# A change to a kernel

A Trainium2 kernel in raw Bass. Each change is traced through the code before it is run; then its result is given, and at the end why.

## The inputs

From the reference program:

~~~python
kernel_name = 'mk_flamingo_gated_d1_seqx_r4_7e499d'
~~~

The reference program's inputs, by name, type and shape:

~~~text
x: float32 [16, 128, 512]
ctx_2048: float32 [16, 128, 512]
g_xattn: float32 [1]
g_ffn: float32 [1]
L0_xattn_gamma: float32 []
L0_ffn_down_w: float32 [512, 256]
L0_ffn_down_b: float32 [256]
L0_ffn_up_w: float32 [256, 512]
L0_ffn_up_b: float32 [512]
L0_ffn_router_w: float32 [512, 8]
L0_ffn_router_b: float32 [8]
L0_ffn_shared_w1: float32 [256, 256]
L0_ffn_shared_b1: float32 [256]
L0_ffn_shared_w2: float32 [256, 256]
L0_ffn_shared_b2: float32 [256]
L0_ffn_core_w: float32 [512, 512]
L0_ffn_core_b: float32 [512]
L0_ffn_e0_w1: float32 [256, 256]
L0_ffn_e0_b1: float32 [256]
L0_ffn_e0_w2: float32 [256, 256]
L0_ffn_e0_b2: float32 [256]
L0_ffn_e1_w1: float32 [256, 512]
L0_ffn_e1_b1: float32 [512]
L0_ffn_e1_w2: float32 [512, 256]
L0_ffn_e1_b2: float32 [256]
L0_ffn_e2_w1: float32 [256, 768]
L0_ffn_e2_b1: float32 [768]
L0_ffn_e2_w2: float32 [768, 256]
L0_ffn_e2_b2: float32 [256]
L0_ffn_e3_w1: float32 [256, 1024]
L0_ffn_e3_b1: float32 [1024]
L0_ffn_e3_w2: float32 [1024, 256]
L0_ffn_e3_b2: float32 [256]
L0_ffn_e4_w1: float32 [256, 256]
L0_ffn_e4_b1: float32 [256]
L0_ffn_e4_w2: float32 [256, 256]
L0_ffn_e4_b2: float32 [256]
L0_ffn_e5_w1: float32 [256, 512]
L0_ffn_e5_b1: float32 [512]
L0_ffn_e5_w2: float32 [512, 256]
L0_ffn_e5_b2: float32 [256]
L0_ffn_e6_w1: float32 [256, 768]
L0_ffn_e6_b1: float32 [768]
L0_ffn_e6_w2: float32 [768, 256]
L0_ffn_e6_b2: float32 [256]
L0_ffn_e7_w1: float32 [256, 1024]
L0_ffn_e7_b1: float32 [1024]
L0_ffn_e7_w2: float32 [1024, 256]
L0_ffn_e7_b2: float32 [256]
~~~

## The kernel

This version passes the check below. Parts that the changes do not touch are left out, as marked.

~~~python
from contextlib import ExitStack
import numpy as np
import concourse.bass as bass
from concourse import mybir
F32 = mybir.dt.float32
F16 = mybir.dt.float16
U32 = mybir.dt.uint32
I32 = mybir.dt.int32
ALU = mybir.AluOpType
ACT = mybir.ActivationFunctionType
AX = mybir.AxisListType
P = 128
B, D, L = 16, 128, 512
NH, DH = 8, 16
QUADS = NH // 2
LB = L // P
# ... lines 17 to 19 left out
E = len(HID)
LAT = 256
# ... lines 22 to 39 left out
G4 = 4
NG = B // G4
BLK = 256
ROWS = B * D
REGION = ROWS + BLK
DUMP = E * REGION
HALVES = [1 if t <= 4 else 2 for t in TILES[:E]]
HBASE = [sum(HALVES[:e]) for e in range(E)]
NJ = (2 * ROWS // BLK + E - 1) * 2 - HALVES.count(1)
K2_LT, K2_ONE, K2_J, K2_H, K2_BASE, K2_PACK = 0, 64, 128, 192, 200, 208
# ... lines 50 to 52 left out
META = 16
ROW = 2 * LAT + 2 * META
class Tally:
    def __init__(self, sem, step=1):
        self.sem, self.step, self.value, self.at = sem, step, 0, {}
    def plan(self, *key, n=1):
        self.value += self.step * n
        self.at[key] = self.value
# ... lines 61 to 64 left out
    def wait(self, tally, *key, apart=False):
        if key not in tally.at:
            assert self.turn is None and key[0] < 0
            return
        v = tally.at[key]
        if self.turn is not None:
            later = (key[0] + self.period,) + key[1:]
            v = v + self.turn * (tally.at[later] - v)
            if apart or self.apart:
                v = self.eng.to_reg(v)
                self.eng.wait_ge(self.setup.sem, self.setup.value)
        self.eng.wait_ge(tally.sem, v)
# ... lines 77 to 107 left out
def constants():
# ... lines 109 to 123 left out
    low = np.arange(P)[:, None] < np.arange(P)[None, :]
# ... lines 125 to 134 left out
def program(nc, x, ctx_kv, gx, gf, gamma, wall, bcol, b2, rw, rb, upb, coreb, const, ones, out):
    x1s = nc.dram_tensor("x1_rows", [B, P, L], F32, kind="Internal").ap()
    us = nc.dram_tensor("u_rows", [B, P, L], F32, kind="Internal").ap()
    sq = nc.dram_tensor("q_scratch", [B, P, PARTS, L], F16, kind="Internal").ap()
    sk = nc.dram_tensor("k_scratch", [B, P, PARTS, L], F16, kind="Internal").ap()
# ... lines 140 to 143 left out
        sem = lambda n: whole.enter_context(nc.semaphore(n))
# ... lines 145 to 168 left out
def attention(nc, c, keep, sb, ps, sem, x, ctx_kv, gx, gf, gamma, wall, const, ones, x1s, us, sq, sk, sd):
    cst, whi, wlo, gate = keep["cst"], keep["whi"], keep["wlo"], keep["gate"]
    ident = cst[:, K_ID:K_ID + P]
    A = lambda n, s, d=F32: sb(n, s, d, c)
# ... lines 173 to 179 left out
        own = [A(f"{n}{i}", [P, 2, QUADS // 2, L], F16) for n in ("QS", "KS")]
# ... lines 181 to 186 left out
    QS, KS, VT = zip(*pair)
# ... lines 188 to 204 left out
    T = lambda n, step=1: Tally(sem(n), step)
# ... lines 206 to 214 left out
    t_max, t_dve, t_pool = T("dve_max"), T("dve_small"), T("pool")
    t_cst.plan("all")
    t_lead, t_lead_k = T("dve_lead"), T("act_lead")
    for what in ("veps", "qf", "qh", "ql"):
# ... lines 219 to 315 left out
    def sync(sp, tail):
        def stack(ck, b, g, side):
            scr, dst, stored = ((sq, QS[b % 2], t_sq), (sk, KS[b % 2], t_sk))[side]
            ck.wait(stored, b)
            ck.wait(t_ring, b - 2, "st", 4 * g + 3, 3)
            for a in range(2):
                src = scr[ck.index(b)].rearrange("(n a g d) r q -> g a (d r) n q", a=2, g=2, d=DH)[g, a]
                sp.dma_start(dst[HALF * a:HALF * a + K_QK, g, :, :], src).then_inc(t_stk[g][b % 2].sem, 16)
# ... lines 324 to 337 left out
        def load_weights(ck, n):
            ck.wait(t_pool, n - 2, "wlo")
            sp.dma_start(wst[n % 2], wall[:, bass.ds(ck.index(n) * WCH, WCH)]).then_inc(t_wl[n % 2].sem, 16)
        def body(ck, w):
            b, t, s = w + 1, w - 2, w - 3
            if w < 0:
                load_x(ck, 0)
                for dst, src in ((gate[:, 0:1], gx.partition_broadcast(P)),
                                 (gate[:, 1:2], gf.partition_broadcast(P))):
                    sp.dma_start(dst, src).then_inc(t_gates.sem, 16)
# ... lines 348 to 376 left out
            elif b < B:
                for side in (1, 0):
                    scr, hl, high, t_, last = ((sq, qhl, 0, t_sq, "ql"), (sk, khl, 1, t_sk, "kl"))[side]
                    ck.wait(t_pool, b, last)
# ... lines 381 to 422 left out
        over_windows(sp, body, tail, apart=True)
    def tensor(pe, tail):
# ... lines 425 to 429 left out
        def body(ck, w):
            if w < 0:
                return
            for kind, b, *rest in pe_jobs(w):
# ... lines 434 to 444 left out
                elif kind == "st":
                    s, j = rest
                    g, lb = s // 4, s % 4
# ... lines 448 to 456 left out
                elif kind == "pv":
                    s, half = rest
                    g, lb = s // 4, s % 4
# ... lines 460 to 478 left out
                else:
# ... lines 480 to 484 left out
                    for n in range(2):
                        lb = 2 * a + n
# ... lines 487 to 489 left out
    def scalar(act, tail):
        act.dma_start(ct[0], ctx_kv[0]).then_inc(t_c[0].sem, 16)
        act.wait_ge(t_c[0].sem, t_c[0].at[0,])
        act.copy(khl[0][:, 1, :], ct[0]).then_inc(t_lead_k.sem, 1)
# ... lines 494 to 507 left out
        def value_sums(ck, b, s):
            ck.wait(t_pv, b, s)
            ck.wait(t_pool, b - 1, "nb")
            ck.wait(t_ds, b - 1)
            act.copy(U[s // 4][:, :], pv[:, :]).then_inc(t_ev.sem, 1)
        def body(ck, w):
# ... lines 514 to 516 left out
            for kind, b, *rest in pe_jobs(w):
# ... lines 518 to 526 left out
                bank = ring[place[key] % 3]
                ck.wait(t_ring, *key)
                if kind == "st":
# ... lines 530 to 532 left out
                    act.activation(Pb[4 * (s % 2) + j][:, :], bank[:, :], ACT.Exp).then_inc(t_use.sem, 1)
# ... lines 534 to 539 left out
                elif kind == "m":
                    g, = rest
                    ck.wait(t_m[g], b - 1)
                    act.mul(mrow[g][:, :], bank[0:16, 0:P], -1.0).then_inc(t_use.sem, 1)
# ... lines 544 to 610 left out
    def gpsimd(pool, tail):
        pool.memset(minus_half[:, :], -0.5).then_inc(t_vt.sem, 1)
        def job(ck, b, what):
# ... lines 614 to 623 left out
            elif what == "num":
                ck.wait(t_pool, b, "nb")
# ... lines 626 to 738 left out
    def free_sums(eng):
        eng.wait_ge(t_pool.sem, t_pool.at[B - 1, "nb"])
# ... lines 741 to 751 left out
def ffn(nc, c, keep, sb, ps, sem, ends, x1s, us, bcol, b2, rw, rb, upb, coreb, const, out):
    cst, whi, wlo, gate = keep["cst"], keep["whi"], keep["wlo"], keep["gate"]
    ident = cst[:, K_ID:K_ID + P]
    A = lambda n, s, d=F32: sb(n, s, d, c)
    X, XA, u = keep["X"], keep["XA"], keep["u"]
    gsc = nc.dram_tensor("g_rows", [DUMP + BLK, ROW // 2], F32, kind="Internal").ap()
    ysum = nc.dram_tensor("y_sums", [2 * (ROWS + BLK), LAT], F32, kind="Internal").ap()
    by_token = ysum.rearrange("(t p s) c -> p t s c", p=P, s=2)
    xbs = nc.dram_tensor("xb_rows", [B, P, L], F32, kind="Internal").ap()
    uh, ul = A("uh", [P, LB, L], F16), A("ul", [P, LB, L], F16)
    bc, b2s, rws, rbb, tb, lp, gb, zs, Z = (keep[n] for n in ("bc", "b2s", "rws", "rbb", "tb", "lp", "gb", "zs", "Z"))
    uf = A("uf", [P, LB, L])
    gbs = u[:, :, :].rearrange("p t q -> p (t q)").bitcast(F16)
    gbh, gbl = (gbs[:, k * NT * 32:(k + 1) * NT * 32].rearrange("p (n c) -> p n c", c=32) for k in range(2))
    gf_, gh, gl = A("gf", [P, 2, L]), A("gh", [P, 2, L], F16), A("gl", [P, 2, L], F16)
    lg, pe_, pp, t8, t8i = A("lg", [P, G4, E]), A("pexp", [P, G4, E]), A("pp", [P, G4, E]), A("top", [P, G4, 8]), A("topi", [P, G4, 8], U32)
    red = A("red", [P, 8, G4])
    ef, m1, m2 = A("ef", [P, 2, G4]), A("m1", [P, G4, E]), A("m2", [P, G4, E])
    Gp, ident16 = A("Gp", [P, G4, 32 * STACK]), A("id16", [P, P], F16)[:, :]
    ms, csum, carry = A("msum", [P, G4, E], F16), A("csum", [P, E]), A("carry", [P, NG + 1, E], F16)
    cs2, tabs, GT = A("cst2", [P, NCONST2]), A("tabs", [P, 8 * sum(HALVES)]), [A(f"GT{i}", [32 * STACK, L], F16) for i in range(2)]
    Zs = Z[:, :].bitcast(F16)[0:32 * STACK, 0:LAT]
    lower, everyone = (cs2[:, n:n + P // 2].bitcast(F16) for n in (K2_LT, K2_ONE))
    rk, pk, slf = A("rk", [P, G4, E]), A("pk", [P, 2, G4, E]), A("slf", [P, 2, G4])
    Ga, Gb = pk[:, 0], pk[:, 1]
    slots, gat = A("slots", [P, NG, 2, G4], U32), A("gat", [P, 2, G4])
    nf, nz, ni, nb = A("nf", [P, E]), A("nz", [P, E], I32), A("ni", [P, E], I32), A("nb", [P, E], I32)
    hc = A("hc", [P, 4, 16])
    ro, wo, bo, eo = (A(n, [P, NJ], I32) for n in ("ro", "wo", "bo", "eo"))
    bcur = A("bcur", [P, 2, 8])
    meta = [A(f"meta{i}", [P, 2, META]) for i in range(4)]
    gcur, to = A("gcur", [P, 4, 2]), A("to", [P, 2, 2], U32)
    tmp = [v[:, :, :].rearrange("p k q -> p (k q)") for v in (uh, ul)]
    wide_, wide2 = (v.bitcast(F32)[:, 0:NJ * E].rearrange("p (j e) -> p j e", e=E) for v in tmp)
    tr = tmp[0].bitcast(F32)[:, NJ * E:NJ * (E + 3)].rearrange("p (n j) -> p n j", n=3)
    ti = tmp[1].bitcast(I32)[:, NJ * E:NJ * (E + 6)].rearrange("p (n j) -> p n j", n=6)
    row_of = lambda r, i: rows[i] if i < 2 or r else firsts[i - 2]
    sah = [b2s[:, :].bitcast(F16), A("sah1", [P, L], F16)[:, :]]
    sal = [A(f"sal{i}", [P, L], F16)[:, :] for i in range(2)]
    rows = [A(f"rows{i}", [P, ROW // 2])[:, :].bitcast(F16) for i in range(2)]
    guh, gul = A("guh", [P, LB, L], F16), A("gul", [P, LB, L], F16)
    XB = A("XB", [P, G4, L])
    ysb = [A(f"ysb{i}", [P, 2, LAT]) for i in range(2)]
    acc = A("acc", [P, B, LAT])
    quarter = lambda r: acc[:, G4 * r:G4 * r + G4, :].rearrange("p t c -> p (t c)").bitcast(F16)
# ... lines 797 to 806 left out
    lane = lambda n: acc[:, 2 * (n % 8):2 * (n % 8) + 2, :]
    blank = flat(u)[:, 0:ROW].rearrange("p (a c) -> p a c", a=2)
    xl = [uf[:, k, :] for k in range(LB)] + [gf_[:, 0, :], gf_[:, 1, :], flat(gh).bitcast(F32), flat(gl).bitcast(F32)]
    xl += [XA[:, k, :] for k in range(G4)]
    oh, ol = ([flat(v)[:, i * 1024:(i + 1) * 1024].rearrange("p (k q) -> p k q", k=2) for i in range(2)] for v in (uh, ul))
    Y = [ps(f"Y{i}", [P, G4, LAT], c) for i in range(2)]
    EH = [ps(f"EH{i}", [P, 2, L], c) for i in range(2)]
    H = [EH[i // 2][:, i % 2, :] for i in range(4)]
    N = [Y[i // 2][:, 2 * (i % 2):2 * (i % 2) + 2, :].rearrange("p t q -> p (t q)") for i in range(4)]
    RT = [Y[1][:, 2 * i:2 * i + 2, :].rearrange("p t q -> p (t q)").bitcast(F16) for i in range(2)]
    EY = [Y[1][:, 2 * i:2 * i + 2, :] for i in range(2)]
    T = lambda n, step=1: Tally(sem(n), step)
# ... lines 819 to 824 left out
    t_pe, t_act, t_dve, t_pool = T("f_pe"), T("f_act"), T("f_dve"), T("f_pool")
    t_sc = [T(f"scatter_out{i}", 16) for i in range(G4)]
    t_sf = [T(f"first_scatter_out{i}", 16) for i in range(2, G4)]
    scattered = lambda r, i: t_sf[i - 2] if r == 0 and i >= 2 else t_sc[i]
    t_zr = T("zero_rows", 16)
    t_gt = [T(f"block_in{i}", 16) for i in range(4)]
    t_mt = [T(f"meta_in{i}", 16) for i in range(4)]
    t_ad = [T(f"y_added{i}", 16) for i in range(2)]
    t_as, t_dz = T("sums_out", 16), T("dump_zero", 16)
    t_dz.plan("all", n=B + 2)
    t_al = [T(f"sums_in{n}", 16) for n in range(8)]
# ... lines 836 to 847 stand in the diff
        cur = lambda ops: [(r, *o) for o in ops if r < NG]
        old = lambda ops: [(r - 1, *o) for o in ops if r > 0]
        if r == 0:
# ... lines 851 to 857 stand in the diff
        last = r == NG - 1
        older = lambda ops: [(r - 2, *o) for o in ops if r > 1]
        if engine == "pe":
            ahead = cur(four("uT")) + older([("y", 1)]) + old([("a", 0), ("a", 1)]) + \
                cur([("lg", 0), ("lt", 0), ("h", 0), ("h", 1), ("rk", 0)] + ([("tot", 0)] if last else [])) + \
                (old([("y", 0)]) + cur(four("rt")) + old([("core", 0)]) if last else old([("y", 0), ("core", 0)]) + cur(four("rt"))) + \
                cur([("gt", 0)]) + old([("core", 1), ("core", 2)])
            if last:
                return ahead + old([("y", 1)]) + cur([("a", 0), ("a", 1)]) + old([("core", 3)]) + cur([("y", 0), ("y", 1)])
# ... lines 867 to 885 stand in the diff
        for o in [o for r in BODIES for o in seq(name, r)]:
            if o[1] != "sc":
                tally.plan(*o)
    for r in range(NG):
        t_xx[r % 2].plan(r)
        t_uu[r % 2].plan(r)
        for t in range(G4):
            scattered(r, t).plan(r, t, n=2)
        if r < NG - 1:
            t_xs.plan(r, n=G4)
    early = {(0, "uT", k): k for k in range(LB)}
    early |= {(0, "lg", 0): 0, (0, "lt", 0): 1, (0, "h", 0): 2, (0, "h", 1): 3}
    moved = {(t_act, (0, "lg", 0)): (t_dve, (0, "lpc", 0))}
    for o in [(r, *o) for r in range(NG) for o in (("sah", 0), ("sah", 1), ("pexp", 1), ("e2", 0))]:
# ... lines 900 to 906 stand in the diff
        moved[t_act, (0, "uh", k)] = t_pool, (0, "uhp", k)
    ring = []
    for o in [o for r in BODIES for o in seq("pe", r) if o not in early]:
        if o[1] in ("uT", "lg", "lt", "h", "a", "gt", "core", "rk", "tot"):
            ring.append(o)
    place = {o: n for n, o in enumerate(ring)}
    bank = lambda *o: N[early[o]] if o in early else H[place[o] % 4]
    t_ah, t_sum = T("f_high"), T("f_sum")
    for j in range(NJ):
# ... lines 916 to 924 left out
    t_dve.plan("E", NJ - 1, "y")
    for j in range(NJ + 1):
        if j < NJ:
# ... lines 928 to 932 left out
    for j in range(NJ):
# ... lines 934 to 937 left out
    C_ORDER = list(range(12, 16)) + list(range(12))
    FIN, TURN = "fin", "ot"
    C_STEPS = [(TURN, 0), (TURN, 1)]
    for n in range(B):
        C_STEPS += [(FIN, n)] + ([(TURN, n + 2)] if n + 2 < B else [])
    for i in range(G4):
        t_pe.plan(NG - 1, "core", i)
        t_dve.plan(NG - 1, "core", i)
    sum_of = lambda n: t_sum if n < G4 else t_pool
# ... lines 947 to 953 stand in the diff
        else:
            t_dve.plan("C", n, FIN)
            t_o.plan("C", n)
    token = lambda n: Y[n % 4 // 2][:, 2 * (n % 2), :].rearrange("p (k q) -> p k q", k=2)
    piece = lambda v, n: v[n // G4 % 2][:, :, n % G4 * P:(n % G4 + 1) * P]
    where = {t: (xl[n], n) for n, t in enumerate(C_ORDER[4:])}
    for n, t in enumerate(C_ORDER[4:]):
        t_xl[n].plan(t)
    def summands(n):
        one, two = (lane(n)[:, k, :] for k in range(2))
        return one, one, two
    t_z, t_zd, t_zp = T("f_z"), T("f_zd"), T("f_zp")
    def wait(eng, tally, *key):
        tally, key = moved.get((tally, key), (tally, key))
        if key in tally.at:
            eng.wait_ge(tally.sem, tally.at[key])
        else:
            assert key[0] in (-1, NG) or key[0] == "C" and key[1] < 0, key
    def sync(sp):
# ... lines 973 to 1000 left out
        def spare_zeros():
            for lane_ in range(2):
                sp.dma_start(by_token[:, B:B + 2, lane_, :], zrow.unsqueeze(1).broadcast_to([P, 2, LAT])).then_inc(t_dz.sem, 16)
        def zeros_out(ck, w):
            sp.dma_start(by_token[:, ck.index(w), 1, :], zrow).then_inc(t_dz.sem, 16)
        def tables_in():
            for dst, src in ((b2s[:, :], b2), (rws[:, :, :], rw), (tb[:, :], upb.partition_broadcast(P)),
                             (lp[:, :], coreb.partition_broadcast(P)),
                             (rbb[:, :, :], rb.unsqueeze(0).broadcast_to([G4, E]).partition_broadcast(P))):
                sp.dma_start(dst, src).then_inc(t_in.sem, 16)
        def rest():
            last_x1, last_u = ends["late"]["sync"]
            load_u(2)
            last_u()
            last_x1()
            load_u(3)
            def sums(r):
                wait(sp, t_act, r, "acc", 1)
# ... lines 1019 to 1028 stand in the diff
            for r in range(NG - 1):
                if 1 <= r < NG - 2:
                    load_x(r + 1)
                if r == NG - 2:
                    sp.wait_ge(t_zd.sem, 10)
                    sp.dma_start(blocks(gsc[DUMP:DUMP + BLK, :]), blank).then_inc(t_zr.sem, 16)
                for t in range(G4):
                    if r == 0 and t == 1:
# ... lines 1037 to 1046 left out
            def all_rows_out():
# ... lines 1048 to 1051 left out
                sp.wait_ge(t_zr.sem, 16 * (E + 1))
            place_of = lambda j: sp.value_load(ro[0:1, j:j + 1], min_val=0, max_val=DUMP)
            def load(j, at):
                if j >= 4:
                    wait(sp, t_pe, "E", j - 4, "h", 1)
                sp.dma_start_transpose(gT[j % 4], gsc[bass.ds(at, BLK), 0:LAT].bitcast(F16)).then_inc(t_gt[j % 4].sem, 16)
# ... lines 1058 to 1060 left out
                sp.dma_start(meta[j % 4][:, :, :], blocks(gsc[bass.ds(at, BLK), LAT:LAT + META])).then_inc(t_mt[j % 4].sem, 16)
# ... lines 1062 to 1072 left out
            wait(sp, t_pe, NG - 1, "a", 1)
            xloads = C_ORDER[4:12]
            for j in range(NJ - 3):
                load(j + 3, place_of(j + 3))
                if j == 4:
                    load_x(NG - 1)
                if j >= 3 and j % 3 == 0 and xloads:
                    t = xloads.pop(0)
# ... lines 1081 to 1092 stand in the diff
            for n, t in enumerate(C_ORDER):
                wait(sp, t_dve, "C", n, FIN)
                sp.dma_start(out[t], XB[:, t - 12, :] if t >= 12 else where[t][0]).then_inc(t_o.sem, 16)
                if n + 8 < B:
                    load_sums(n + 8)
            sp.wait_ge(t_o.sem, t_o.value)
        return {"zeros": zeros_out, "spare zeros": spare_zeros, "column table": column_in, "tables": tables_in, (B - 1, "column"): in_15, (B, "loads"): in_16, B + 1: before_17}, rest
    def tensor(pe):
        def three(dst, wc, mh, ml, first, last, swap=False, skip=False):
            for n, (a, b) in enumerate(((whi, mh), (wlo, mh), (whi, ml))):
                l, r = (b, a[:, wc]) if swap else (a[:, wc], b)
                m = pe.matmul(dst, l, r, start=first and n == 0, stop=last and n == 2, skip_group_check=skip)
# ... lines 1105 to 1111 left out
            return m
        def bank_free(o):
            if place[o] >= 4:
                read_out(*ring[place[o] - 4])
        def read_out(q, name, i):
            if True:
                if name == "lt":
# ... lines 1119 to 1126 stand in the diff
                    wait(pe, t_dve, q, "gtl", 0)
                else:
                    wait(pe, t_act, q, name, i)
        def do(r, name, i):
            if (r, name, i) in place:
                bank_free((r, name, i))
                dst = bank(r, name, i)
            elif (r, name, i) in early:
                dst = bank(r, name, i)
                if name != "uT":
                    wait(pe, t_act, 0, "uT", early[0, name, i])
            if name == "uT":
                if i == 0:
                    wait(pe, t_uu[r % 2], r)
                for t in range(G4):
                    m = pe.transpose(dst[:, t * P:t * P + P], ub[r][:, t, i * P:i * P + P], ident)
            elif name == "lg":
                for k in range(LB):
                    wait(pe, t_act, r, "uT", k)
                    m = pe.matmul(dst[32 * k:32 * k + 32, :], rws[:, k, :], uf[:, k, :], start=True, stop=True)
            elif name == "lt":
                wait(pe, t_act, r, "lg", 0)
                for t in range(G4):
                    m = pe.transpose(dst[:, t * P:t * P + P], lp[:, t * P:t * P + P], ident)
            elif name == "h":
                for k in range(LB):
                    if i == 0:
                        wait(pe, t_act, r, "uh", k)
                        wait(pe, t_dve, r, "ul", k)
                    c0 = C_DOWN + k * LAT + i * P
                    m = three(dst, slice(c0, c0 + P), uh[:, k, :], ul[:, k, :], k == 0, k == LB - 1)
                    if r and i == 0 and k == 1:
                        do(r, "lt", 0)
            elif name == "a":
                if i == 0:
                    for k in range(2):
                        wait(pe, t_pool, r, "gh", k)
                        wait(pe, t_dve, r, "gl", k)
                for k in range(2):
                    c0 = C_W1 + (FIRST[E] + i) * LAT + k * P
                    m = three(dst, slice(c0, c0 + P), gh[:, k, :], gl[:, k, :], k == 0, k == 1)
            elif name == "rt":
                for k in range(2 if i == 0 else 0):
                    wait(pe, t_pool, r, "gh", k)
                    wait(pe, t_dve, r, "gl", k)
# ... lines 1172 to 1175 left out
                for n, g_ in enumerate((gh, gl)):
# ... lines 1177 to 1179 left out
            elif name == "rk":
                wait(pe, t_dve, r, "r", "ms")
                pe.matmul(dst[:, 0:G4 * E], lower, ms[:, :, :].rearrange("p t e -> p (t e)"), start=True, stop=False, skip_group_check=True)
                for t in range(G4 - 1):
                    m = pe.matmul(dst[:, (t + 1) * E:G4 * E].rearrange("p (t e) -> p t e", e=E), everyone,
                                  ms[:, t, :].unsqueeze(1).broadcast_to([P, G4 - 1 - t, E]),
                                  start=False, stop=False, skip_group_check=True)
# ... lines 1187 to 1194 stand in the diff
                    m = pe.transpose(dst[0:32 * STACK, t * P:t * P + P], Gp[:, t, :], ident)
            elif name == "y":
                if i == 0:
                    if r == 0:
                        pe.wait_ge(t_z.sem, 8)
                    wait(pe, t_act, r - 1, "acc", 1)
                else:
                    wait(pe, t_dve, r, "gtl", 0)
                wait(pe, t_pool, r, "sah", i)
                wait(pe, t_dve, r, "sal", i)
                for t in range(G4):
                    dst = Y[0][:, t, :]
                    c0 = C_W2 + (FIRST[E] + i) * LAT
                    cols = slice(t * P, t * P + P)
                    m = three(dst, slice(c0, c0 + LAT), sah[i][:, cols], sal[i][:, cols], i == 0 and t % 2 == 0, False, swap=True, skip=True)
                    if i == 1:
                        m = pe.matmul(dst, GT[r % 2][:, t * P:t * P + P], Zs, start=False, stop=True, skip_group_check=True)
            elif name == "core":
                m = core(r, i, dst)
            m.then_inc(t_pe.sem, 1)
        def core(r, i, dst):
            for k in range(LB):
# ... lines 1217 to 1220 left out
                m = three(dst, slice(c0, c0 + L), guh[:, k, cols], gul[:, k, cols], k == 0, k == LB - 1, swap=True)
            return m
        def hidden(j, v):
            wait(pe, t_gt[j % 4], j)
            g = gT[j % 4]
            for n in range(2):
# ... lines 1227 to 1231 left out
                for s in range(2):
                    tile = 2 * n + s
                    dst = EH[j % 2][:, n, s * BLK:(s + 1) * BLK]
                    for k in range(2):
                        wc = bass.ds(v + (C_W1 + tile * LAT + k * P), P)
                        m = three(dst, wc, g[:, k, :], g[:, 2 + k, :], k == 0, k == 1)
                m.then_inc(t_pe.sem, 1)
        def output(j, v):
# ... lines 1240 to 1244 left out
            for n in range(2):
                wait(pe, t_ah, "E", j, n)
                wait(pe, t_dve, "E", j, n)
                for s in range(2):
                    tile = 2 * n + s
                    wc = bass.ds(v + (C_W2 + tile * LAT), LAT)
# ... lines 1251 to 1263 left out
        def rest():
# ... lines 1265 to 1268 left out
            for o in seq("pe", 0):
# ... lines 1270 to 1274 left out
                if o[1:] == ("gt", 0):
                    pe.wait_ge(t_z.sem, 5)
                    wait(pe, t_dve, 0, "r", "lred")
# ... lines 1278 to 1292 left out
            for n in range(2):
                wait(pe, t_act, "E", NJ - 1, n)
                wait(pe, t_act, "E", NJ - 2, n)
            for i in range(G4):
                core(NG - 1, i, H[i]).then_inc(t_pe.sem, 1)
            for kind, n in C_STEPS:
                if kind == TURN:
                    wait(pe, sum_of(n), "C", n, "sum")
                    wait(pe, t_dve, "C", n - 4, "ol")
                    if n in (2, 3):
                        wait(pe, t_dve, "E", NJ - 4 + n, "y")
                    for k in range(2):
                        m = pe.transpose(token(n)[:, k, :], lane(n)[:, 0, k * P:(k + 1) * P], ident)
                else:
                    wait(pe, t_dve, "C", n, "ol")
                    if n < G4:
                        wait(pe, t_dve, NG - 1, "core", n)
                    wait(pe, t_dve, "C", n - G4, FIN)
                    for k in range(2):
                        c0 = C_UP + k * L
                        m = three(H[n % G4], slice(c0, c0 + L), piece(oh, n)[:, k, :], piece(ol, n)[:, k, :], k == 0, k == 1, swap=True)
# ... lines 1314 to 1317 left out
    def scalar(act):
        def do(r, name, i):
            if (r, name, i) in place or (r, name, i) in early:
                src = bank(r, name, i)
                wait(act, t_pe, r, name, i)
            if name == "uT":
                wait(act, t_act, r - 1, "guh", i)
                wait(act, t_dve, r - 1, "gul", i)
                m = act.copy(uf[:, i, :], src)
            elif name == "uh":
                wait(act, t_pe, r - 1, "h", 1)
                m = act.copy(uh[:, i, :], bank(r, "uT", i))
            elif name == "lg":
                wait(act, t_pe, r - 1, "lt", 0)
                m = act.copy(lp[:, :], src)
            elif name == "h":
                wait(act, t_pool, r - 1, "gh", i)
                wait(act, t_dve, r - 1, "gl", i)
                m = act.activation(gf_[:, i, :], src, ACT.Gelu, bias=bc[:, NTS + i:NTS + i + 1])
            elif name == "a":
                wait(act, t_pool, r - 1, "sah", i)
                wait(act, t_dve, r - 1, "sal", i)
                b_ = FIRST[E] + i
                m = act.activation(sa[i], src, ACT.Gelu, bias=bc[:, b_:b_ + 1])
            elif name == "gu":
                wait(act, t_dve, r, "ul", i)
                wait(act, t_pe, r, "lg", 0)
                wait(act, t_act, r, "uT", i)
                m = act.activation(uf[:, i, :], uf[:, i, :], ACT.Gelu)
            elif name == "guh":
                wait(act, t_act, r, "gu", i)
                wait(act, t_pe, r - 1, "core", G4 - 1)
                m = act.copy(guh[:, i, :], uf[:, i, :])
            elif name == "row":
                wait(act, t_pe, r, "rt", i)
                if r != 1 or i < 2:
                    wait(act, t_sc[i], r - 1, i)
                if r == 1 and i == 2:
                    ends["last"](act)
                m = act.copy(row_of(r, i)[:, 0:2 * LAT], RT[i % 2][:, 0:2 * LAT])
            elif name == "pexp":
                wait(act, t_dve, r, "r", "lcl")
                if r:
# ... lines 1361 to 1366 stand in the diff
            elif name == "gh":
                wait(act, t_act, r, "h", i)
                wait(act, t_pe, r - 1, "rt", G4 - 1)
                m = act.copy(gh[:, i, :], gf_[:, i, :])
            elif name == "sah":
                wait(act, t_act, r, "a", i)
                wait(act, t_pe, r - 1, "y", i)
                if r == 0 and i == 0:
                    act.wait_ge(t_z.sem, 6)
                m = act.mul(sah[i], sa[i], 0.1)
            elif name == "gt":
                if r >= 2:
                    wait(act, t_pe, r - 2, "y", 1)
                m = act.copy(GT[r % 2][:, :], src[0:32 * STACK, :])
            elif name == "acc":
# ... lines 1382 to 1387 left out
                m = act.copy(acc[:, G4 * r + 2 * i:G4 * r + 2 * i + 2, :], Y[0][:, 2 * i:2 * i + 2, :])
            m.then_inc(t_act.sem, 1)
        def columns(j):
            v = act.value_load(bo[0:1, j:j + 1], min_val=0, max_val=8 * (sum(HALVES) - 1))
            if j >= 2:
                wait(act, t_act, "E", j - 2, 1)
            act.copy(bcur[:, j % 2, :], tabs[:, bass.ds(v, 8)]).then_inc(t_bc.sem, 1)
        def gates(j):
            v = act.value_load(eo[0:1, j:j + 1], min_val=0, max_val=E - 1)
# ... lines 1397 to 1399 left out
            act.copy(gcur[:, j % 4, :].unsqueeze(2), meta[j % 4][:, :, bass.ds(v, 1)]).then_inc(t_gc.sem, 1)
        def rest():
            do(0, "e2", 0)
            ends["products"](act)
            for r in BODIES:
                for o in seq("act", r):
                    if r == 0 and o[1] in ("pexp", "e2"):
# ... lines 1407 to 1410 left out
                    if o == (0, "guh", 3):
                        act.wait_ge(t_z.sem, 4)
                        act.wait_ge(t_dz.sem, t_dz.value)
                        act.copy(zs[:, :], Y[0][:, 0, :]).then_inc(t_z.sem, 1)
                    elif o == (0, "row", 3):
                        act.wait_ge(t_z.sem, 6)
                        act.copy(Zs, Y[0][0:32 * STACK, 2, :]).then_inc(t_z.sem, 1)
# ... lines 1418 to 1421 left out
            for j in range(NJ):
                for n in range(2):
# ... lines 1424 to 1436 left out
                    act.copy(ah[j % 2][:, 2 * n:2 * n + 2, :], af[j % 2][:, 2 * n:2 * n + 2, :]).then_inc(t_ah.sem, 1)
# ... lines 1438 to 1441 left out
            for n in range(B):
                wait(act, t_pe, "C", n, TURN)
                wait(act, t_pe, "C", n - 8, FIN)
                act.copy(piece(oh, n), token(n)).then_inc(t_act.sem, 1)
# ... lines 1446 to 1452 left out
    def vector(dve):
# ... lines 1454 to 1459 left out
        k2 = lambda n: cs2[:, n:n + E]
        def route(r, what):
# ... lines 1462 to 1489 left out
            if what == "pn":
                wait(dve, t_pool, r, "pexp", 1)
# ... lines 1492 to 1498 left out
            if what == "psum":
                if r:
                    own("pq")
                else:
                    wait(dve, t_pool, r, "pexp", 1)
# ... lines 1504 to 1507 left out
            if what == "q2":
                return dve.tensor_tensor(pp[:, :, :], pe_[:, :, :], m2[:, :, :], ALU.mult)
# ... lines 1510 to 1515 left out
            if what in ("m1", "m2"):
                own("ef")
                n = int(what[1]) - 1
                return dve.tensor_tensor((m1, m2)[n][:, :, :], iota, wide(ef[:, n, :]), ALU.is_equal)
            if what == "ms":
                own("m2")
                wait(dve, t_pe, r - 1, "rk", 0)
                return dve.tensor_tensor(ms[:, :, :], m1[:, :, :], m2[:, :, :], ALU.add)
            if what == "cs":
                own("ms")
                return dve.tensor_reduce(csum[:, :], ms[:, :, :].rearrange("p t e -> p e t"), AX.X, ALU.add)
            if what == "ca":
                own("cs")
                return dve.tensor_tensor(carry[:, r + 1, :], carry[:, r, :], csum[:, :], ALU.add)
            if what == "rk":
                wait(dve, t_pe, r, "rk", 0)
                return dve.tensor_tensor(rk[:, :, :], bank(r, "rk", 0)[:, 0:G4 * E].rearrange("p (t e) -> p t e", e=E),
                                         k2(K2_BASE).unsqueeze(1).broadcast_to([P, G4, E]), ALU.add)
            if what in ("p1", "p2"):
                own("rk")
# ... lines 1536 to 1538 left out
                return dve.tensor_tensor(pk[:, n, :, :], rk[:, :, :], (m1, m2)[n][:, :, :], ALU.mult)
# ... lines 1540 to 1545 left out
            if what == "g1":
                wait(dve, t_pool, r, "e2", 0)
# ... lines 1548 to 1550 left out
            if what in ("G1", "G2"):
# ... lines 1552 to 1555 left out
                return dve.tensor_tensor((Ga, Gb)[n], (m1, m2)[n][:, :, :], wide(gat[:, n, :]), ALU.mult)
            if what == "Gi":
                wait(dve, t_pe, r - 1, "gt", 0)
                wait(dve, t_dve, r - 1, "meta", G4 - 1)
                return dve.tensor_copy(Gp[:, :, META - 1], cs2[:, K2_ID + G4 * r:K2_ID + G4 * r + G4])
            if what == "G":
                own("G2")
                wait(dve, t_pe, r - 1, "gt", 0)
                wait(dve, t_dve, r - 1, "meta", G4 - 1)
                ga, gb_ = (v.unsqueeze(2).broadcast_to([P, G4, STACK, E]) for v in (Ga, Gb))
                return dve.tensor_tensor(copies[:, :, :, 0:E], ga, gb_, ALU.add)
# ... lines 1567 to 1575 stand in the diff
            if what == "nb":
                own("ni")
                return dve.tensor_scalar(nb[:, :], ni[:, :], 8, None, ALU.logical_shift_right)
            if what == "H":
                own("nb")
                return dve.tensor_tensor(hc[:, 0, 8:16], nb[:, :], k2(K2_H), ALU.mult)
            if what in ("c1", "c2", "c3"):
                n = int(what[1])
                own(("H", "c1", "c2")[n - 1])
                d = 1 << (n - 1)
                return dve.tensor_tensor(hc[:, n, 8:16], hc[:, n - 1, 8:16], hc[:, n - 1, 8 - d:16 - d], ALU.add)
            if what == "ex":
                own("c3")
                return dve.tensor_tensor(csum[:, :], hc[:, 3, 8:16], hc[:, 0, 8:16], ALU.subtract)
            if what == "A":
                own("ex")
                wait(dve, t_pe, NG - 1, "h", 1)
                return dve.tensor_tensor(wide_, jota.unsqueeze(2).broadcast_to([P, NJ, E]), per_j(csum[:, :]), ALU.is_ge)
            if what == "M1":
                own("A")
                return dve.tensor_tensor(wide2, wide_, per_j(k2(K2_PACK)), ALU.mult)
            if what == "r1":
                own("M1")
                return dve.tensor_reduce(tr[:, 0, :], wide2, AX.X, ALU.add)
            if what == "M2":
                own("r1")
                return dve.tensor_tensor(wide2, wide_, per_j(hc[:, 0, 7:15]), ALU.mult)
            if what == "r2":
                own("M2")
                return dve.tensor_reduce(tr[:, 1, :], wide2, AX.X, ALU.add)
            if what == "dx":
                own("c3")
                return dve.tensor_copy(nf[:, :], hc[:, 3, 8:16])
            if what == "pki":
                own("r1")
                return dve.tensor_copy(ti[:, 0, :], tr[:, 0, :])
            if what == "D":
                own("r2")
                return dve.tensor_tensor(ti[:, 1, :], jota, tr[:, 1, :], ALU.subtract)
            if what == "valid":
                own("dx")
                return dve.tensor_scalar(tr[:, 2, :], jota, nf[:, E - 1:E], None, ALU.is_lt)
            if what == "e":
                own("pki")
# ... lines 1620 to 1624 left out
            if what == "f":
                own("pki")
                return dve.tensor_scalar(ti[:, 5, :], ti[:, 0, :], 8, None, ALU.logical_shift_right)
            if what == "b":
                own("h")
                own("D")
# ... lines 1631 to 1664 left out
        def do(r, name, i):
# ... lines 1666 to 1677 left out
            elif name == "gl":
                wait(dve, t_act, r, "h", i)
                wait(dve, t_pool, r, "gh", i)
# ... lines 1681 to 1684 left out
            elif name == "sal":
                wait(dve, t_pool, r, "sah", i)
                m = dve.scalar_tensor_tensor(out=sal[i], in0=sa[i], scalar=0.1, in1=sah[i],
                                             op0=ALU.mult, op1=ALU.subtract)
            elif name == "gtl":
                wait(dve, t_act, r, "gt", 0)
                low = GT[r % 2][32:64, :]
# ... lines 1692 to 1700 left out
            elif name == "core":
                wait(dve, t_pe, r, "core", i)
# ... lines 1703 to 1722 left out
        def set_up():
# ... lines 1724 to 1736 left out
            dve.memset(carry[:, 0, :], 0.0).then_inc(t_zd.sem, 1)
# ... lines 1738 to 1746 left out
        def rest():
# ... lines 1748 to 1751 left out
            for r in BODIES:
                if r == NG - 1:
                    wait(dve, t_pe, 2, "uT", LB - 1)
                    dve.memset(blank, 0.0).then_inc(t_zd.sem, 1)
                    dve.wait_ge(t_zd.sem, 9)
                    dve.tensor_copy(blank[:, :, LAT + META - 1], cs2[:, K2_DUMP:K2_DUMP + 2]).then_inc(t_zd.sem, 1)
# ... lines 1758 to 1778 left out
            def token_sum(n):
                wait(dve, t_al[n % 8], "C", n)
                dve.tensor_tensor(*summands(n), ALU.add).then_inc(t_sum.sem, 1)
            token_sum(0)
            for kind, n in C_STEPS:
                if kind == TURN:
                    if n + 1 < G4:
                        token_sum(n + 1)
                    wait(dve, t_act, "C", n, "oh")
# ... lines 1788 to 1790 left out
                wait(dve, t_pe, "C", n, FIN)
                dst = XB[:, t - 12, :] if t >= 12 else where[t][0]
# ... lines 1793 to 1796 left out
        def collect(j):
# ... lines 1798 to 1800 left out
            dve.tensor_scalar(to[:, j % 2, :], meta[j % 4][:, :, META - 1], float(j % 2), None, ALU.add).then_inc(t_to.sem, 1)
# ... lines 1802 to 1806 left out
    def gpsimd(pool):
        cast = lambda dst, src, by=1.0: pool.tensor_scalar(dst, src, by, 1.0, ALU.mult, ALU.mult)
        def do(r, name, i):
            if name == "sc":
                wait(pool, t_dve, r, "meta", i)
# ... lines 1812 to 1817 left out
            if name == "uhp":
                wait(pool, t_dve, 0, "uf", i)
# ... lines 1820 to 1823 left out
            elif name == "gl":
                wait(pool, t_act, r, "h", i)
                wait(pool, t_act, r, "gh", i)
# ... lines 1827 to 1845 left out
        def rest():
# ... lines 1847 to 1868 left out
            for n in range(G4, B):
                wait(pool, t_al[n % 8], "C", n)
# ... lines 1871 to 1892 left out
~~~

## The check

Each version is built for the chip and then run in the instruction-level simulator with its race detector on. The run must end, and the outputs must be finite and agree with the reference within bounds. A version can fail by a data race, a semaphore race, a deadlock, NaN or inf, wrong values, a read of memory that it has not written, or a refusal by the build. The simulator fills memory that was never written with NaN and refuses most reads of bytes that still belong to an earlier tile. The race detector takes semaphore waits and drains, with what follows from them, as order. Queue order serves between TensorE's matmuls and transposes, except in the row-tile case below; on another engine it does not order a compute instruction's write after an earlier compute instruction's read, whatever the distance. It also counts as data races, when nothing orders them, two engines on one PSUM bank and 32-partition quadrant, reads included; two matmuls from different row tiles of one tiling mode into one bank and quadrant; and two Pool instructions in which different Q7 cores both read or both write the same 16 partitions, the cores being counted from each operand's start partition. A wait on an engine's compute instruction covers its earlier compute instructions. Most reads of SBUF or PSUM bytes last written under another tensor's name are refused, padding included.

## Change 1, to the kernel above

~~~diff
--- before.py
+++ after.py
@@ -836,12 +836,13 @@
     t_xl = [T(f"xb_in{i}", 16) for i in range(12)]
     t_o = T("f_out", 16)
     R_ = lambda names: [("r", n) for n in names]
-    route_a = [f"max{t}" for t in range(G4)] + [f"idx{t}" for t in range(G4)] + ["ef", "m1", "m2", "ms", "cs", "ca"]
+    route_a = [f"max{t}" for t in range(G4)] + [f"idx{t}" for t in range(G4)] + ["ef", "m1", "m2", "ms"]
+    route_s = ["cs", "ca"]
     route_p = ["psum", "prcp", "q2", "p2s", "dz"]
     route_b = ["rk", "p1", "p2", "sl", "su"]
     route_c = ["g1", "g2", "G1", "G2", "Gi", "G"]
     route_t = ["pn", "pr", "pq"]
-    tables = ["nf", "nz", "ni", "nb", "H", "c1", "c2", "c3", "ex", "dx", "A", "M1", "r1", "M2", "r2", "pki", "D", "valid",
+    tables = ["nf", "ni", "nb", "H", "c1", "c2", "c3", "ex", "dx", "A", "M1", "r1", "M2", "r2", "pki", "D", "valid",
               "e", "h", "t", "f", "b", "sub", "ro0", "ro1", "ro2", "ro", "wo0", "wo", "bo0", "bo"]
     four = lambda name: [(name, k) for k in range(4)]
     def seq(engine, r):
@@ -851,7 +852,7 @@
             return [(0, *o) for o in {
                 "pe": four("uT") + [("lg", 0), ("lt", 0), ("h", 0), ("h", 1), ("rk", 0)] + four("rt") + [("gt", 0)],
                 "act": [("pexp", 1), ("e2", 0), ("h", 0), ("h", 1)] + four("gu") + four("guh") + four("row") + [("gt", 0)],
-                "dve": four("uf") + [("lpc", 0)] + four("ul") + R_(["lred", "lb", "lmx", "lsub", "lcl"] + route_a + route_p) +
+                "dve": four("uf") + [("lpc", 0)] + four("ul") + R_(["lred", "lb", "lmx", "lsub", "lcl"] + route_a + route_s + route_p) +
                        [("gl", 0), ("gl", 1)] + R_(route_c) + four("meta") + R_(route_b) + [("gul", 0), ("gul", 1), ("gtl", 0), ("gul", 2), ("gul", 3)],
                 "pool": four("uhp") + [("gh", 0), ("gh", 1)] + four("sc"),
             }[engine]]
@@ -867,19 +868,20 @@
             return ahead + old([("core", 3)])
         if engine == "act":
             ahead = cur([(n, k) for k in range(LB) for n in ("uT", "uh")]) + old([("a", 0), ("sah", 0)]) + cur([("lg", 0)]) + \
-                old([("a", 1), ("sah", 1)]) + older([("acc", 0), ("acc", 1)]) + cur([("pexp", 1), ("h", 0), ("gh", 0), ("h", 1), ("gh", 1), ("e2", 0)]) + \
+                old([("a", 1), ("sah", 1)]) + older([("acc", 0), ("acc", 1)]) + cur([("pexp", 1), ("h", 0), ("gh", 0), ("h", 1), ("gh", 1), ("e2", 0)] + ([("nz", 0)] if last else [])) + \
                 cur(four("row") + [("gt", 0)] + four("gu"))
             if last:
                 return ahead + old([("acc", 0), ("acc", 1)]) + cur([("a", 0), ("sah", 0), ("a", 1), ("sah", 1)] + four("guh") + [("acc", 0), ("acc", 1)])
             return ahead + cur(four("guh"))
         if engine == "dve":
-            low = lambda i: cur([("gl", i)]) if r == 1 else []
+            low = lambda i: cur([("gl", i)]) if r == 1 or i == 1 else []
             ahead = cur(four("ul")) + old([("sal", 0)]) + cur(R_(["lred", "lb", "lmx", "lsub", "lcl"] + route_a)) + low(0) + \
-                cur(R_(route_t + route_p)) + low(1) + cur(R_(route_b)) + (cur(R_(tables[:2])) if last else []) + \
-                cur(R_(route_c) + four("meta")) + old([("sal", 1), ("core", 0)]) + cur([("gtl", 0)]) + old([("core", 1)]) + \
-                (cur(R_(tables[2:])) if last else []) + old([("core", 2)])
+                cur(R_(route_t + route_p)) + low(1) + ([] if last else cur(R_(route_s))) + cur(R_(route_b)) + \
+                (cur(R_(tables[:1])) if last else []) + \
+                cur(R_(route_c) + four("meta")) + old([("sal", 1), ("core", 0)]) + cur([("gtl", 0)]) + \
+                (cur(R_(tables[1:7])) if last else []) + old([("core", 1)]) + (cur(R_(tables[7:])) if last else []) + old([("core", 2)])
             return ahead + (cur([("sal", 0), ("sal", 1)]) if last else []) + old([("core", 3)]) + cur(four("gul"))
-        return cur(([("gl", 0), ("gl", 1)] if r > 1 else []) + four("sc"))
+        return cur(([("gl", 0)] if r > 1 else []) + four("sc"))
     ENGINES = (("pe", t_pe), ("act", t_act), ("dve", t_dve), ("pool", t_pool))
     BODIES = range(NG)
     for name, tally in ENGINES:
@@ -900,7 +902,7 @@
         moved[t_pool, o] = t_act, o
     for o in [(r, "gh", k) for r in range(1, NG) for k in range(2)]:
         moved[t_pool, o] = t_act, o
-    for o in [(r, "gl", k) for r in range(2, NG) for k in range(2)]:
+    for o in [(r, "gl", 0) for r in range(2, NG)]:
         moved[t_dve, o] = t_pool, o
     for k in range(LB):
         moved[t_act, (0, "uT", k)] = t_dve, (0, "uf", k)
@@ -947,7 +949,7 @@
     for kind, n in C_STEPS:
         t_pe.plan("C", n, kind)
         if kind == TURN:
-            t_al[n % 8].plan("C", n)
+            t_al[n % 8].plan("C", n, n=2 if n < G4 else 1)
             sum_of(n).plan("C", n, "sum")
             t_act.plan("C", n, "oh")
             t_dve.plan("C", n, "ol")
@@ -1019,10 +1021,11 @@
                 sp.dma_start(by_token[:, G4 * r:G4 * r + G4, 0, :], acc[:, G4 * r:G4 * r + G4, :]).then_inc(t_as.sem, 16)
             blocks = lambda d: d.rearrange("(a p) c -> p a c", p=P)
             def fillers():
-                wait(sp, t_dve, NG - 1, "r", "nz")
+                wait(sp, t_act, NG - 1, "nz", 0)
                 for e in range(E):
-                    v = sp.value_load(nz[0:1, e:e + 1], min_val=e * REGION, max_val=e * REGION + ROWS)
-                    sp.dma_start(blocks(gsc[bass.ds(v, BLK), :]), blank).then_inc(t_zr.sem, 16)
+                    v = sp.value_load(nz[0:1, e:e + 1], min_val=0, max_val=ROWS)
+                    region = gsc[e * REGION:(e + 1) * REGION, :]
+                    sp.dma_start(blocks(region[bass.ds(v, BLK), :]), blank).then_inc(t_zr.sem, 16)
             def store_x(r, t):
                 wait(sp, t_dve, r, "core", t)
                 sp.dma_start(xbs[r * G4 + t], xb[r][:, t, :]).then_inc(t_xs.sem, 16)
@@ -1081,12 +1084,14 @@
                     sp.dma_start(where[t][0], xbs[t]).then_inc(t_xl[where[t][1]].sem, 16)
             assert not xloads
             wait(sp, t_pe, "E", NJ - 1, "h", 1)
-            for s in range(2):
+            for s in ((NJ - 2) % 2, (NJ - 1) % 2):
                 sp.wait_ge(t_ad[s].sem, t_ad[s].value)
+                for n in range(G4):
+                    sp.dma_start(lane(n)[:, s, :], by_token[:, C_ORDER[n], s, :]).then_inc(t_al[n].sem, 16)
             def load_sums(n):
                 wait(sp, t_pe, "C", n - 8, TURN)
                 sp.dma_start(lane(n), by_token[:, C_ORDER[n], :, :]).then_inc(t_al[n % 8].sem, 16)
-            for n in range(8):
+            for n in range(G4, 8):
                 load_sums(n)
             for t in C_ORDER[12:]:
                 sp.dma_start(where[t][0], xbs[t]).then_inc(t_xl[where[t][1]].sem, 16)
@@ -1119,8 +1124,11 @@
                     wait(pe, t_dve, q, "r", "lred")
                 elif name == "core":
                     wait(pe, t_dve, q, "core", i)
-                elif name in ("rk", "tot"):
-                    wait(pe, t_dve, q, "r", "rk" if name == "rk" else "nf")
+                elif name == "rk":
+                    wait(pe, t_dve, q, "r", "rk")
+                elif name == "tot":
+                    wait(pe, t_dve, q, "r", "nf")
+                    wait(pe, t_act, q, "nz", 0)
                 elif name == "uT":
                     wait(pe, t_act, q, "uh", i)
                 elif name == "gt":
@@ -1187,8 +1195,9 @@
                 m = pe.matmul(dst[:, 0:G4 * E].rearrange("p (t e) -> p t e", e=E), everyone,
                               carry[:, r, :].unsqueeze(1).broadcast_to([P, G4, E]), start=False, stop=True, skip_group_check=True)
             elif name == "tot":
-                wait(pe, t_dve, r, "r", "ca")
-                m = pe.matmul(dst[:, 0:E], everyone, carry[:, NG, :], start=True, stop=True)
+                for t in range(G4):
+                    m = pe.matmul(dst[:, 0:E], everyone, ms[:, t, :], start=t == 0, stop=False)
+                m = pe.matmul(dst[:, 0:E], everyone, carry[:, r, :], start=False, stop=True)
             elif name == "gt":
                 wait(pe, t_dve, r, "r", "G")
                 for t in range(G4):
@@ -1361,6 +1370,9 @@
                     m = act.activation(pe_[:, :, :], lg[:, :, :], ACT.Tanh, scale=0.5)
                 else:
                     m = act.activation(pe_[:, :, :], lg[:, :, :], ACT.Exp)
+            elif name == "nz":
+                wait(act, t_pe, r, "tot", 0)
+                m = act.copy(nz[0:1, :], bank(r, "tot", 0)[0:1, 0:E])
             elif name == "e2":
                 wait(act, t_dve, r, "r", "dz")
                 m = act.activation(red[:, 4, :], red[:, 3, :], ACT.Tanh, scale=0.5)
@@ -1567,9 +1579,6 @@
             if what == "nf":
                 wait(dve, t_pe, r, "tot", 0)
                 return dve.tensor_copy(nf[:, :], bank(r, "tot", 0)[:, 0:E])
-            if what == "nz":
-                own("nf")
-                return dve.tensor_tensor(nz[:, :], nf[:, :], k2(K2_BASE), ALU.add)
             if what == "ni":
                 own("nf")
                 return dve.tensor_scalar(ni[:, :], nf[:, :], float(BLK - 1), None, ALU.add)
~~~

### Trace

1. Hunks in order.
- 836: `route_a` loses "cs", "ca" to the new `route_s`; `tables` loses "nz". Touches `csum`, `carry`, `t_dve` numbering.
- 851: round 0 VectorE list gains `route_s` at the old place.
- 867: ScalarE gains `("nz", 0)` after `("e2", 0)` in the last round; VectorE takes `("gl", 1)` for every r ≥ 1, `route_s` moves behind `low(1)` and is dropped in the last round; `tables` is split `[:1]`, `[1:7]`, `[7:]`; Pool keeps only `("gl", 0)`.
- 900: `moved` redirects only `(r, "gl", 0)` to `t_pool`.
- 947: `t_al[n]` planned with two increments for n < 4.
- 1019: `fillers` waits on `t_act`, reads `nz` as an offset into `region` of `gsc`.
- 1081: lanes 0 to 3 loaded in halves from `ysum` after each `t_ad[s]`; `load_sums` starts at 4.
- 1119: `read_out` of "tot" waits on "nf" and "nz".
- 1187: "tot" becomes five matmuls over `ms` and `carry[:, r, :]`.
- 1361: ScalarE copies PSUM `bank(r, "tot", 0)[0:1, 0:E]` into `nz[0:1, :]`.
- 1567: VectorE "nz" removed.

2. Numbers. B = 16, G4 = 4, NG = 4, last round r = 3. `hc[:, 0, 8:16]` receives the product of `nb` and `k2(K2_H)` of width E, so E = 8. ROWS = 2048, REGION = 2304.

3. Does "tot" still give the same count? Before: `everyone` times `carry[:, 4, :]`, with `carry[4] = carry[3] + csum` and `csum` the sum of `ms` over t. After: t = 0 with `start=True`, t = 1 to 3 and `carry[:, 3, :]` added on, all into `dst[:, 0:8]`. The sum is the same, both operands F16, output fp32. `carry[:, 3, :]` is written by "ca" of round 2, still planned since 2 is not last. The removed `wait(pe, t_dve, r, "r", "ca")` is replaced by `wait(pe, t_dve, r, "r", "ms")` in "rk", which stands directly before "tot" on TensorE; (3, "ms") is later on VectorE than (2, "ca"), and a wait covers earlier instructions. `ms` has no writer after round 3. Closed.

4. Does the later "cs" break `ms` or `carry`? In rounds 1 and 2 "cs" reads `ms` after `own("ms")`. The next write, "ms" of round r+1, waits `own("m2")`, an instruction later than "cs" of round r, so the read is covered. TensorE "rk" of r+1 reads `carry[:, r+1, :]` behind the same "ms" wait. `carry[:, 4, :]` is now neither written nor read in the printed lines. `csum` in round 3 is written only by "ex", after `own("c3")`, later than round 2's "ca".

5. Who reads the "tot" bank, and what orders them? `bank(3, "tot", 0)` is `H[place % 4]`, one [128, 512] fp32 slice of `EH`, 2 KiB per partition: one bank. Before the change it had one reader:
- VectorE "nf": `wait(dve, t_pe, r, "tot", 0)`, then `dve.tensor_copy(nf[:, :], bank(r, "tot", 0)[:, 0:E])`, partitions 0 to 127, all four quadrants.
- New, ScalarE "nz": `wait(act, t_pe, r, "tot", 0)`, then `act.copy(nz[0:1, :], bank(r, "tot", 0)[0:1, 0:E])`, partition 0, quadrant 0.

Both wait on TensorE alone. The Trainium skill, "PSUM — Partial Sum Buffer", states that two engines on the same bank and quadrant collide, read against read included, and the check counts such a pair as a data race unless waits order it. An indirect order has to be looked for both ways.

6. Is "nz" ordered after "nf"? ScalarE order in round 3: ... `pexp 1, h 0, gh 0, h 1, gh 1, e2, nz, row 0..3`. The latest VectorE event awaited before "nz" is `wait(act, t_dve, r, "r", "dz")` in "e2". VectorE order: `route_a, route_t, route_p (ends "dz"), gl 1, rk, p1, p2, sl, su, nf, g1 ...`. "dz" is seven places before "nf". Through TensorE: "nz" waits for "tot", and "nf" itself waits for "tot", so nothing up to "tot" can depend on "nf". No order this way.

7. Is "nf" ordered after "nz"? The last ScalarE events VectorE awaits before "nf": "pexp" in "pn", "h 1" and "gh 1" in "gl 1" (through `moved`); all precede "nz". The wait on "e2" is in "g1", after "nf", and "e2" precedes "nz" anyway. The first ScalarE event past "nz" that VectorE awaits in print is `wait(dve, t_act, r, "gt", 0)` in "gtl", long after "nf". Through TensorE, "nf" waits for "tot", which precedes "nz". The bodies of "p1", "p2", "sl", "su" are partly left out; "nz" is new on ScalarE and no hunk adds a wait on it there. The new `read_out` waits on both readers, but that only holds back TensorE's next write to the bank; it puts no order between the two reads. The pair on quadrant 0 of that bank is unordered on every schedule.

8. Is the new copy legal? It reads fp32 PSUM on ScalarE and writes I32 into SBUF, one partition, 8 elements. The counts are whole numbers, exact in fp32. The Trainium skill does not say whether this conversion is refused; that stays a small chance of a build refusal. `fillers` reads only `nz[0:1, e:e + 1]`, the row written, behind `wait(sp, t_act, 3, "nz", 0)`, a planned key. An offset of at most 2048 plus BLK 256 gives 2304 = REGION, in bounds, and `region` supplies the base `e * REGION` that the old `min_val` implies.

9. Can the new waits form a cycle? "tot" sits in the ring before "core 0" (round 2), "gt", "core 1", "core 2"; the fourth, (2, "core", 2), waits on "nz". "nz" needs "e2", hence "dz", and "tot", all earlier than that matmul. The only wait inside `fillers` is the one on "nz". No cycle in the printed lines.

10. "gl 1" on VectorE for r = 2, 3. It waits `t_act` "h 1" and, through `moved`, `t_act` "gh 1". "gh 1" follows `wait(act, t_pe, r - 1, "rt", 3)`; the same path already serves r = 1, and the rest of the body is left out. Readers `wait(pe, t_dve, r, "gl", 1)` and `wait(act, t_dve, r - 1, "gl", 1)` now resolve on `t_dve`, where the key is planned; "gl 0" still resolves on `t_pool`.

11. Split sums. For n = 0: two DMAs bring `t_al[0]` to 32, planned 32; `load_sums(8)` brings 48, issued after FIN of n = 0, hence after the wait for 32. n = 4: 16, then 32 for n = 12. Could the wait for 32 be met early? Only two DMAs are in flight and both are needed. Whether adds counted on `t_ad[s]` touch only column s of `ysum` rests on the scatter lines, left out; `to = meta + float(j % 2)` points that way. Whether `lane(0..3)`, `acc[:, 0:8]`, is free one wait earlier also lies in omitted lines.

12. Weighing. The certain fault is the unordered pair of steps 5 to 7: ScalarE "nz" and VectorE "nf" reading one PSUM bank and quadrant in round 3. It comes before the expert loop and before the open points of step 11. A refusal of the converting copy would come earlier but has no printed support. The forecast is a data race, a PSUM bank conflict.

Verdict before the run: it fails with a data race (chance of passing: 6 in 100).

### Result

The version failed with a data race.

~~~text
PsumBankConflict: PSUM bank conflict (core 0): DVE READ(EH0) and the earlier Activation READ(EH0) both use PSUM bank 5, partitions 0-31, and nothing orders them: the earlier instruction is Activation instruction #787 and engine DVE is only synchronized with Activation instructions through #785.
Prior Instruction I-13013 : ACT TensorCopy wait:S[f_pe]>=70 out=[dt.int32@nz_set:[[8, 1], [1, 8]]] in=[dt.float32@EH0_set+512:[[1024, 1], [1, 8]]]  update:S[f_act]++1
Current Instruction I-16167 : DVE TensorCopy wait:S[f_pe]>=70 out=[dt.float32@nf_set:[[8, 128], [1, 8]]] in=[dt.float32@EH0_set+512:[[1024, 128], [1, 8]]]  update:S[f_dve]++1
~~~

## Trying a fix

Steps 5 to 7 found this fault. ACT I-13013 is "nz" and DVE I-16167 is "nf". Both wait only for f_pe>=70 and read EH0+512, bank 5. A wait on "nz" before "nf" supplies the order without holding up the copy for `fillers`.

~~~diff
--- before.py
+++ after.py
@@ -1579,4 +1579,5 @@
             if what == "nf":
                 wait(dve, t_pe, r, "tot", 0)
+                wait(dve, t_act, r, "nz", 0)
                 return dve.tensor_copy(nf[:, :], bank(r, "tot", 0)[:, 0:E])
             if what == "ni":
~~~

The key (3, "nz", 0) is planned on `t_act`, so the ScalarE read is complete before VectorE reads the bank. "nz" needs only "tot" and, through "e2", "dz"; both precede "nf" without needing it, so no cycle arises. No count or space changes. A second fault may still show, in the converting copy or in the earlier loads of lanes 0 to 3, whose surroundings are partly left out. The printed order speaks for a pass. Chance of passing: 82 in 100.

The patched version passed the check.

The run confirms that one wait orders the two reads, and that the halved loads of lanes 0 to 3 and the converting copy pass beside it; no hunk was tested alone, and the patched version was not run on a chip. The patch cures the fault and gives up the overlap of "nf" with "nz". The forecast's sentence that "nz" needs only "tot" and, through "e2", "dz" is too narrow: ScalarE's order also puts `("gh", 1)` and the work ahead of it before "nz", with the waits of that work.

## Why change 1 failed

The check and the Trainium skill, "PSUM — Partial Sum Buffer", agree on the rule: two engines on one bank and quadrant collide, read against read included. Before the change "nf" was the only printed reader of the "tot" result in that bank, and "nz" was computed from `nf` in SBUF. On a chip, reads that overlap in time can end with status 1004 and wrong data, here the expert counts.

The trace in hindsight. Steps 5 to 7 decided it and hold. The gap from #785 to #787 fits step 7's order "gh 1", "e2", "nz", if #785 is "gh 1", which is likely. The runs settle step 8's doubt: the converting copy builds. The patched version keeps the split loads of step 11 and the moved "gl 1" of step 10, and the check reported no fault in either. Steps 7, 10 and 11 rested partly on left-out lines, step 4 on the unprinted `own`, and step 8 on the unprinted `K2_BASE` values. The 8-element patterns in the message confirm step 2's inferred E = 8.

To carry over. When a change adds or moves a PSUM read onto another engine, list every engine that reads or writes that bank and quadrant while the read can run, and find what orders each of those accesses against the read: a wait between the two, or a chain of waits through other engines. A shared wait on the producing matmul, or a TensorE wait on both readers, does not by itself order two reads.
